# A change to a kernel

A Trainium2 kernel in raw Bass for eight cores. Each change is traced through the code before it is run; then its result is given, and at the end why.

## The inputs

The reference program's inputs, by name, type and shape, before any split over the cores:

~~~text
x: float32 [64, 64, 256]
ctx_2048: float32 [64, 64, 256]
L0_xattn_ln_w: float32 [256]
L0_xattn_ln_b: float32 [256]
L0_xattn_wq: float32 [2048, 256]
L0_xattn_wq_scale: float32 []
L0_xattn_q_in_scale: float32 [256]
L0_xattn_wqx: float32 [2048, 256]
L0_xattn_wqx_scale: float32 []
L0_xattn_qx_in_scale: float32 [256]
L0_xattn_wk: float32 [1024, 256]
L0_xattn_wk_scale: float32 []
L0_xattn_k_in_scale: float32 [256]
L0_xattn_wv: float32 [1024, 256]
L0_xattn_wv_scale: float32 []
L0_xattn_v_in_scale: float32 [256]
L0_xattn_w_kv_x: float32 [2048, 256]
L0_xattn_qln_w: float32 [128]
L0_xattn_qln_b: float32 [128]
L0_xattn_kln_w: float32 [128]
L0_xattn_kln_b: float32 [128]
L0_xattn_qxln_w: float32 [128]
L0_xattn_qxln_b: float32 [128]
L0_xattn_kxln_w: float32 [128]
L0_xattn_kxln_b: float32 [128]
L0_xattn_wproj: float32 [256, 4096]
L0_xattn_proj_w_scale: float32 []
L0_xattn_proj_in_scale: float32 []
L0_xattn_proj_smooth: float32 [4096]
L0_ffn_gate_w: float32 [8, 256]
L0_ffn_w1: float32 [8, 256, 176]
L0_ffn_w3: float32 [8, 256, 176]
L0_ffn_w2: float32 [8, 176, 256]
L0_ffn_sw1: float32 [256, 352]
L0_ffn_sw3: float32 [256, 352]
L0_ffn_sw2: float32 [352, 256]
~~~

## The kernel

This version passes the check below. Parts that the changes do not touch are left out, as marked.

~~~python
from contextlib import ExitStack
import concourse.bass as bass
from concourse import mybir
F32 = mybir.dt.float32
F16 = mybir.dt.float16
BF16 = mybir.dt.bfloat16
U16 = mybir.dt.uint16
ALU = mybir.AluOpType
ACT = mybir.ActivationFunctionType
AX = mybir.AxisListType
RMAX = bass.bass_isa.ReduceOp.max
P = 128
H = 256
KC = H // P
# ... lines 15 to 20 left out
BLK = 512
# ... lines 22 to 36 left out
UP_AT = {(0, "mid"): (0,), (1, "early"): (1,), (1, "mid"): (2,), (1, "late"): (3,), (2, "early"): (4,), (2, "mid"): (5,),
         (3, "early"): (6,)}
DOWN_AT = {(1, "early"): (0,), (1, "mid"): (1,), (1, "late"): (2,), (2, "early"): (3,), (2, "mid"): (4,), (3, "early"): (5,),
           (3, "end"): (6,)}
UP_AT_DRAIN = {(0, "mid"): (0,), (0, "late"): (1,), (1, "fill"): (2,), (1, "mid"): (3,), (1, "late"): (4,), (2, "early"): (5,), (2, "late"): (6,)}
GATE_AT_DRAIN = {(0, "mid"): (0,), (1, "early"): (1,), (1, "mid"): (2,), (1, "late"): (3,), (2, "early"): (4,), (3, "early"): (5, 6)}
TANH_AT_DRAIN = {(0, "mid"): (0,), (1, "early"): (1,), (1, "mid"): (2,), (1, "late"): (3,), (2, "early"): (4,), (2, "mid"): (5,), (3, "early"): (6,)}
DOWN_AT_DRAIN = {(1, "late"): (0,), (2, "early"): (1,), (2, "late"): (2, 3), (3, "end"): (4, 5)}
UP_AT_LAST = {(0, "early"): (0, 1), (0, "mid"): (2,), (0, "late"): (3,), (1, "early"): (4,), (1, "mid"): (5,), (1, "late"): (6,)}
TANH_AT_LAST = UP_AT_LAST
GATE_AT_LAST = {(0, "early"): (0,), (0, "mid"): (1, 2), (0, "late"): (3,), (1, "early"): (4,), (1, "mid"): (5,), (1, "late"): (6,)}
DOWN_AT_LAST = {(1, "early"): (0, 1), (1, "mid"): (2,), (1, "late"): (3,), (2, "late"): (4,), (3, "end"): (5, 6)}
DEPTH = 4
def back(t, j, d):
    return t + (j - d) // 4, (j - d) % 4
def bass_xattn_moe(nc, x, cond, wqT, wkT, wvT, wqxT, wkvT, wprojT, w1T, w3T, w2, gateT, vecs, out):
    es = ExitStack()
    with es:
        def sb(name, shape, dt=F32):
            return es.enter_context(nc.sbuf_tensor(name, shape, dt))
        def sem(name):
            return es.enter_context(nc.semaphore(name))
        w_attn = sb("w_attn", [P, KC, ATTN_COLS], F16)
        w_kv = sb("w_kv", [P, KC, 2048])
        w_proj = sb("w_proj", [P, 32, H], BF16)
        w_up = sb("w_up", [P, 2, KC, 256 * NU])
        w_down = sb("w_down", [P, 2 * NU, H])
# ... lines 64 to 74 left out
        out_scale = sb("out_scale", [P, 1])
# ... lines 76 to 82 left out
        xin = sb("xin", [P, H])
        cin = sb("cin", [P, H])
        xres = sb("xres", [P, H])
# ... lines 86 to 88 left out
        yln = sb("yln", [P, H])
        zln = sb("zln", [P, H])
# ... lines 91 to 100 left out
        minus_mean = sb("minus_mean", [P, 2, 12])
        shift = sb("shift", [P, 2, 12])
        rstd = sb("rstd", [P, 2, 12])
        qkT = sb("qkT", [P, 12, P])
        vals = sb("vals", [P, 4, BLK])
        smax = sb("smax", [P, 8])
        shifted = sb("shifted", [P, 8, 64])
        ex = sb("ex", [P, 8, 64])
# ... lines 109 to 118 stand in the diff
        f_mv = sb("f_mv", [P, 2])
        f_r = sb("f_r", [P, 1])
        xn = sb("xn", [P, H])
        xnT = sb("xnT", [P, 2, KC, P])
        g_col = sb("g_col", [P, 8])
        g_sh = sb("g_sh", [P, E])
        g_ex = sb("g_ex", [P, E])
        g_sc = sb("g_sc", [P, E])
# ... lines 127 to 129 left out
        g_sel = sb("g_sel", [P, E])
        comb = sb("comb", [P, E])
        rest = sb("rest", [P, E])
        comb3 = sb("comb3", [P, 4, 32], BF16)
        combT = sb("combT", [P, P], BF16)
        combs = sb("combs", [P, 2 * NU, P])
        th = sb("th", [P, DEPTH, 2, P])
# ... lines 137 to 143 stand in the diff
        s_wkv = [sem(f"wkv_in{j}") for j in range(2)]
        s_wp = [sem(f"wproj_in{j}") for j in range(4)]
        s_up = sem("wup_in")
        in_abs_ready, in_peak_ready = sem("in_abs_ready"), sem("in_peak_ready")
        const_step = sem("const_step")
        tab_step = sem("tab_step")
        pad_zeroed = sem("pad_zeroed")
        apart = sem("apart")
        x_in, c_in, r_in, out_sent = sem("x_in"), sem("cond_in"), sem("res_in"), sem("out_sent")
        z_transposed, c_transposed = sem("z_transposed"), sem("cond_transposed")
        proj_done, qk_transposed, scores_done = sem("proj_done"), sem("qk_transposed"), sem("scores_done")
        p_transposed, pv_done, o_done = sem("p_transposed"), sem("pv_done"), sem("o_done")
        xn_transposed, gate_done, comb_transposed = sem("xn_transposed"), sem("gate_done"), sem("comb_transposed")
        spread_done, up_done, down_done = sem("spread_done"), sem("up_done"), sem("down_done")
        zT_ready, condT_ready, raw_ready, v_ready = sem("zT_ready"), sem("condT_ready"), sem("raw_ready"), sem("v_ready")
        qkT_ready, exp_done, pT_ready, cat_scaled = sem("qkT_ready"), sem("exp_done"), sem("pT_ready"), sem("cat_scaled")
# ... lines 160 to 163 left out
        stats_done, soft_step, quant_step = sem("stats_done"), sem("soft_step"), sem("quant_step")
        xhat_ready, xhat_act, xhat_pool = sem("xhat_ready"), sem("xhat_act"), sem("xhat_pool")
        o_added, ln2_step, gate_step = sem("o_added"), sem("ln2_step"), sem("gate_step")
        gated, out_ready, comb3_ready = sem("gated"), sem("out_ready"), sem("comb3_ready")
        ln1_pow, ln2_pow, rstd_step, p_ready = sem("ln1_pow"), sem("ln2_pow"), sem("rstd_step"), sem("p_ready")
        x1_kept, act_ready = sem("x1_kept"), sem("act_ready")
        def by(per, t, k):
            return max(0, min(per * t + k, per * TILES))
        def has(t, j=0):
            return 0 <= 4 * t + j < QUADS
# ... lines 174 to 187 left out
        def tanhs(f, j, place):
            if not ffn(f):
                return ()
            return (TANH_AT_LAST if last_tile(f) else TANH_AT_DRAIN if in_drain(f) else UP_AT).get((j, place), ())
        def earlier(u):
            return u + DEPTH * ((NU - 1 - u) // DEPTH)
        def downs(f, j, place):
# ... lines 195 to 202 stand in the diff
            banks = (V_BANK, P_BANK[1], P_BANK[0], H_BANK) if last_tile(f) else (H_BANK, *P_BANK) if in_drain(f) else (H_BANK,)
            return bank[banks[u % len(banks)]]
        def run(eng, step):
            for j in (0, 1, 2, 3):
                step(-1, j)
            for t in range(TILES + 2):
                for j in range(4):
                    step(t, j)
        def spread_to(f, q, a, b):
            where = (T_BANK[0], S_BANK, T_BANK[1], T_BANK[0]) if last_tile(f) else (T_BANK[0], Y_BANK, T_BANK[0], T_BANK[0])
            return bank[where[q]][:, P * a:P * b]
        block = es.enter_context(nc.Block())
        @block.sync
        def _(sp):
            sp.dma_start(vec[:, :], vecs).then_inc(s_vec, 16)
            def load_kv(h):
                for c0 in (512 * h, 1024 + 512 * h):
                    sp.dma_start(w_kv[:, :, c0:c0 + BLK], wkvT[:, c0:c0 + BLK].rearrange("(c p) n -> p c n", p=P))\
                      .then_inc(s_wkv[h], 16)
            sp.dma_start(xin[:, :], x[0:P, :]).then_inc(x_in, 16)
            sp.dma_start(cin[:, :], cond[0:P, :]).then_inc(c_in, 16)
            sp.dma_start(xres[:, :], x[0:P, :]).then_inc(r_in, 16)
            def next_input(t):
                sp.wait_ge(ln1_step, by(6, t, 3))
                sp.dma_start(xin[:, :], x[bass.ts(t + 1, P), :]).then_inc(x_in, 16)
            def condition(t):
# ... lines 229 to 235 stand in the diff
                    condition(t)
                if t < TILES - 1:
                    next_input(t)
                if t < TILES:
                    residual(t)
                sp.wait_ge(out_ready, by(1, t - 2, 1))
                sp.dma_start(out[bass.ts(t - 2, P), :], yout[:, :]).then_inc(out_sent, 16)
            next_input(0)
            sp.wait_ge(s_attn[0], 48)
            sp.wait_ge(s_attn[1], 48)
# ... lines 246 to 248 left out
            sp.dma_start(w_gate[:, :, :], gateT.rearrange("(c p) n -> p c n", p=P)).then_inc(s_wg, 16)
            for w, src in enumerate((w1T, w3T)):
                sp.dma_start(w_up[:, w, :, 0:FI], src.rearrange("(c p) n -> p c n", p=P)).then_inc(s_up, 16)
            next_input(1)
            full = FI // P
            sp.dma_start(w_down[:, 0:full, :], w2[0:full * P, :].rearrange("(c p) n -> p c n", p=P)).then_inc(s_wd, 16)
            sp.dma_start(w_down[0:FI - full * P, full, :], w2[full * P:FI, :]).then_inc(s_wd, 16)
# ... lines 256 to 258 left out
            sp.wait_ge(out_sent, 16 * TILES)
        @block.gpsimd
        def _(pool):
            done = [0]
            def made(instruction):
                instruction.then_inc(const_step, 1)
                done[0] += 1
                pool.wait_ge(const_step, done[0])
# ... lines 267 to 274 left out
            def load_proj(j):
                pool.dma_start(w_proj[:, 8 * j:8 * j + 8, :], wprojT[1024 * j:1024 * j + 1024, :]
                               .rearrange("(c p) n -> p c n", p=P)).then_inc(s_wp[j], 16)
            made(pool.memset(minus_half[:, :], -0.5))
            load_attn(0, TQ, wqT, 0, 1024)
            load_attn(0, TK, wkT, 0, 512)
            def identity(m):
                made(pool.memset(m[:, :], 0.0))
                made(pool.affine_select(out=m[:, :], in_=m[:, :], compare_op=ALU.not_equal, fill=1.0, base=0,
                                        pattern=[[-1, P]], channel_multiplier=1))
            identity(ident)
            def expert_band(q):
                rows = expert_rows[32 * q:32 * q + 32, :]
                made(pool.affine_select(out=rows, in_=rows, compare_op=ALU.is_ge, fill=0.0, base=0,
                                        pattern=[[1, 2 * NU * P]], channel_multiplier=-I))
                made(pool.affine_select(out=rows, in_=rows, compare_op=ALU.is_ge, fill=0.0, base=I - 1,
                                        pattern=[[-1, 2 * NU * P]], channel_multiplier=I))
            def setup_later(t, j):
                if (t, j) == (-1, 0):
                    made(pool.memset(eps_head[:, :, :], P * EPS))
                    pool.wait_ge(ln1_pow, 2)
                    pool.wait_ge(in_abs_ready, 1)
                    pool.partition_all_reduce(in_peak[:, :], in_abs[:, :], P, RMAX).then_inc(in_peak_ready, 1)
                    pool.wait_ge(in_peak_ready, 1)
                if (t, j) == (-1, 1):
                    load_attn(0, TV, wvT, 0, 512)
                    load_self(1)
# ... lines 302 to 309 stand in the diff
                if (t, j) == (0, 2):
                    load_proj(2)
                    load_proj(3)
                if (t, j) == (0, 3):
                    made(pool.memset(expert_rows[:, :], 1.0))
                    expert_band(0)
                if (t, j) == (1, 0):
# ... lines 317 to 322 left out
                if (t, j) == (1, 2):
                    made(pool.memset(tri[:, :, :], 1.0))
                    pool.wait_ge(p_ready, by(4, t, j))
                    made(pool.affine_select(out=tri[:, :, :], in_=tri[:, :, :], compare_op=ALU.is_ge, fill=0.0, base=-1,
                                            pattern=[[1, E], [-1, E]], channel_multiplier=0))
                    made(pool.memset(comb3[:, :, :], 0.0))
                    made(pool.memset(comb3[:, 0, E:NE], 0.5))
            def power(s, dst, src, per, t, k):
                pool.tensor_scalar(dst, src, 1.0, EPS, ALU.mult, ALU.add).then_inc(s, 1)
                pool.wait_ge(s, by(per, t, k + 1))
                pool.tensor_tensor(dst, dst, minus_half[:, 0:1], ALU.pow).then_inc(s, 1)
            def step(t, j):
# ... lines 335 to 351 left out
                if has(t, j):
# ... lines 353 to 355 left out
                    t2, j2 = back(t, j, 2)
                    pool.wait_ge(xhat_ready, by(4, t2, j2 + 1))
                    pool.wait_ge(xhat_act, by(4, t2, j2 + 1))
# ... lines 359 to 383 left out
                t1, j1 = back(t, j, 1)
                if has(t1, j1):
                    pool.wait_ge(exp_done, by(4, t1, j1 + 1))
                    pool.wait_ge(soft_step, by(16, t1, 4 * j1 + 4))
                    t2, j2 = back(t, j, 2)
                    pool.wait_ge(p_transposed, by(4, t2, j2 + 1))
# ... lines 390 to 394 left out
                weigh("late")
                if has(t + 1) and j == 0:
                    pool.wait_ge(ln1_step, by(6, t + 1, 2))
                    pool.sem_inc(apart, 1)
                    power(ln1_pow, ln_r[:, :], ln_mv[:, 1:2], 4, t + 1, 0)
                if has(t + 1) and j == 1:
                    pool.wait_ge(ln1_step, by(6, t + 1, 5))
# ... lines 402 to 408 stand in the diff
                setup_later(t, j)
            run(pool, step)
        @block.scalar
        def _(act):
            act.wait_ge(const_step, 1)
            act.activation(g_ex[:, :], minus_half[:, 0:E], ACT.Exp)
            act.wait_ge(tab_step, 1)
            def step(t, j):
                b = j % 2
                t1, j1 = back(t, j, 1)
                t2, j2 = back(t, j, 2)
                cross1 = j1 >= 2
                def evac_T(blk):
                    ln = (V_KXLN if cross1 else V_KLN) if blk == 0 else (V_QXLN if cross1 else V_QLN)
                    act.wait_ge(qk_transposed, by(12, t1, 3 * j1 + blk + 1))
                    if blk == 0:
                        act.wait_ge(scores_done, by(4, t2, j2 + 1))
                    tb = T_BANK[blk % 2]
                    act.activation(qkT[:, 4 * blk:4 * blk + 4, :].rearrange("p a b -> p (a b)"), bank[tb][:, :],
                                   ACT.Identity, scale=ln_scale[:, (ln - V_QLN) // 2:(ln - V_QLN) // 2 + 1],
                                   bias=vec[:, ln + 1:ln + 2]).then_inc(qkT_ready, 1)
                def evac_raw(blk):
                    act.wait_ge(proj_done, by(16, t, 4 * j + blk + 1))
                    act.wait_ge(qk_transposed, by(12, t2, 3 * j2 + blk + 1))
                    act.activation(raw[:, b, 4 * blk:4 * blk + 4, :].rearrange("p a b -> p (a b)"),
                                   bank[P_BANK[blk % 2]][:, :], ACT.Copy).then_inc(raw_ready, 1)
                def evac_values():
# ... lines 436 to 442 stand in the diff
                    if q == 0:
                        act.wait_ge(act_ready, by(NU, t - 3, NU))
                    n = min(4, 2 * NU - 4 * q)
# ... lines 446 to 460 stand in the diff
                    f = t - 2
                    for u in tanhs(f, j, place):
                        act.wait_ge(up_done, by(NU, f, u + 1))
                        if u >= DEPTH:
                            act.wait_ge(gated, by(14, f, 2 * (u - DEPTH) + 1))
                        else:
                            act.wait_ge(gated, by(14, f - 1, 2 * earlier(u) + 1))
# ... lines 468 to 471 left out
                if has(t1, j1):
# ... lines 473 to 475 left out
                if has(t1, j1):
# ... lines 477 to 479 left out
                if has(t1, j1):
                    evac_T(2)
                if ffn(t - 2) and not last_tile(t - 2) and j == 1:
                    spread_out(1)
                tanh("early")
                if ffn(t - 1) and j == 3:
                    act.wait_ge(xn_transposed, by(1, t - 1, 1))
                    act.wait_ge(up_done, by(NU, t - 3, NU))
                    act.activation(xnT[:, (t - 1) % 2, :, :].rearrange("p c n -> p (c n)"), bank[T_BANK[0]][:, 0:H],
                                   ACT.Copy).then_inc(xnT_ready, 1)
# ... lines 490 to 499 stand in the diff
                    act.wait_ge(xqkv_step, by(8, t, 1))
                    for c in range(KC):
                        last = act.activation(zT[:, c, :], bank[T_BANK[0]][:, c * P:c * P + P], ACT.Identity,
                                              scale=vec[:, V_LNW + c:V_LNW + c + 1], bias=vec[:, V_LNB + c:V_LNB + c + 1])
                    last.then_inc(zT_ready, 1)
                if has(t) and j == 0:
                    act.wait_ge(c_transposed, by(1, t, 1))
# ... lines 507 to 514 stand in the diff
                    act.activation(combT[:, :], bank[T_BANK[1]][:, 0:64].bitcast(BF16), ACT.Copy).then_inc(combT_ready, 1)
                if has(t1, j1):
                    act.wait_ge(soft_step, by(16, t1, 4 * j1 + 2))
                    act.wait_ge(p_ready, by(4, t2, j2 + 1))
# ... lines 519 to 526 stand in the diff
                    spread_out(2)
                tanh("mid")
                if ffn(t - 2) and not last_tile(t - 2) and j == 0:
                    spread_out(0)
                if j == 0:
                    evac_values()
                if ffn(t - 1) and j == 3:
                    act.wait_ge(gate_step, by(17, t - 1, 2))
                    act.activation(g_ex[:, :], g_sh[:, :], ACT.Exp).then_inc(gexp_done, 1)
                if ffn(t - 2) and not last_tile(t - 2) and j == 1:
                    spread_out(2)
                if ffn(t - 2) and j == (1 if last_tile(t - 2) else 2):
                    spread_out(3)
                if has(t, j):
                    act.wait_ge(rstd_step, by(44, t, 11 * j + 11))
                    for h in range(4, 8):
# ... lines 543 to 549 stand in the diff
        def _(dve):
            dve.memset(w_up[:, :, :, FI:256 * NU], 0.0).then_inc(pad_zeroed, 1)
            dve.memset(w_down[96:128, 2 * NU - 1, :], 0.0).then_inc(pad_zeroed, 1)
            dve.wait_ge(s_vec, 16)
            in_scales = vec[:, V_IN:V_IN + 8].rearrange("p (a c) -> p a c", c=KC)
            dve.tensor_reduce(in_abs[:, :], in_scales, AX.X, ALU.max, apply_absolute_value=True).then_inc(in_abs_ready, 1)
            dve.reciprocal(inv_in[:, :], vec[:, V_IN:V_IN + 8])
            dve.reciprocal(inv_smooth[:, :], vec[:, V_SMOOTH:V_SMOOTH + 32])
            dve.tensor_scalar(ln_scale[:, :], vec[:, V_QLN:V_QLN + 8:2], float(P) ** 0.5, None, ALU.mult)
            dve.tensor_tensor(out_scale[:, :], vec[:, V_PW:V_PW + 1], vec[:, V_PI:V_PI + 1], ALU.mult).then_inc(tab_step, 1)
            def tables():
# ... lines 561 to 572 left out
                dve.wait_ge(const_step, 4)
# ... lines 574 to 602 left out
            def quantise(s, t, src, mask, dst, per, k, wait_dst):
# ... lines 604 to 614 left out
                def pull():
                    dve.wait_ge(s, by(per, t, k + 4))
                    wait_dst()
                    dve.tensor_tensor(dst, src, mask, ALU.subtract).then_inc(s, 1)
                return clip, binade, magic, push, pull
            def step(t, j):
                b = j % 2
                t1, j1 = back(t, j, 1)
                t2, j2 = back(t, j, 2)
                t3, j3 = back(t, j, 3)
                flat = "p a b -> p (a b)"
                def nothing():
# ... lines 627 to 637 stand in the diff
                    dve.wait_ge(raw_ready, by(12, t, 3 * j + blk + 1))
                    if blk == 0:
                        dve.wait_ge(rstd_step, by(44, t2, 11 * j2 + 11))
                    for h in range(4 * blk, 4 * blk + 4):
                        last = dve.bn_stats(stats[:, b, h, :], raw[:, b, h, :])
                    if blk == 2:
                        last.then_inc(stats_done, 1)
# ... lines 645 to 652 left out
                def finish(f):
                    dve.wait_ge(down_done, by(NU, f, NU))
                    if not last_tile(f):
                        dve.wait_ge(x1_kept, by(1, f, 1))
                    dve.wait_ge(out_sent, by(16, f - 1, 16))
                    dve.tensor_tensor(yout[:, :], bank[Y_BANK][:, 0:H], (x1 if last_tile(f) else x1keep)[:, :], ALU.add)\
# ... lines 659 to 664 left out
                sc = bank[S_BANK][:, :].rearrange("p (g t) -> p g t", t=64)
                def gate_unit(place):
                    fu = t - 2
                    for u in gates(fu, j, place):
# ... lines 669 to 673 left out
                        gated_u = gu[:, u % DEPTH, :, :].rearrange(flat)
                        dve.scalar_tensor_tensor(gated_u, th[:, u % DEPTH, :, :].rearrange(flat), 1.0, up_bank(fu, u)[:, 0:256],
# ... lines 676 to 683 left out
                def first_inputs():
                    for i, ty in enumerate((TK, TQ, TV)):
                        scaled_input(ty).then_inc(first_in, 1)
                        dve.wait_ge(first_in, 8 * i + 1)
                        for part in quantise(first_in, 0, xs[:, ty].rearrange(flat), xm[:, ty].rearrange(flat),
                                             xq[:, ty].rearrange(flat), 8, 8 * i + 1, nothing):
# ... lines 690 to 699 left out
                if has(t) and j == 0:
                    xclip, xbinade, xmagic, xpush, xpull = quantise(
                        xx_step, t, xs[:, 3].rearrange(flat), xm[:, 3].rearrange(flat),
                        xq[:, 3].rearrange(flat), 8, 1, nothing)
# ... lines 704 to 707 left out
                due = ffn(t - 2) and j == 0
                def rank_greater():
                    if due:
                        dve.wait_ge(gate_step, by(17, t - 2, 5))
                        dve.tensor_tensor(g_gt[:, :, :], sc_f, sc_e, ALU.is_gt).then_inc(gate_step, 1)
                def rank_equal():
                    if due:
# ... lines 715 to 721 stand in the diff
                    if due:
                        dve.wait_ge(gate_step, by(17, t - 2, 8))
                        dve.tensor_tensor(g_gt[:, :, :], g_gt[:, :, :], g_eq[:, :, :], ALU.add).then_inc(gate_step, 1)
                def rank_sum():
                    if due:
                        dve.wait_ge(gate_step, by(17, t - 2, 9))
                        dve.tensor_reduce(g_rank[:, :], g_gt[:, :, :], AX.X, ALU.add).then_inc(gate_step, 1)
# ... lines 729 to 755 left out
                    if due:
                        dve.wait_ge(gate_step, by(17, t - 2, 16))
                        dve.tensor_copy(comb3[:, 1, 0:E], rest[:, :]).then_inc(gate_step, 1)
                def weights_low():
                    if due:
                        dve.wait_ge(gate_step, by(17, t - 2, 17))
                        dve.tensor_tensor(comb3[:, 2, 0:E], rest[:, :], comb3[:, 1, 0:E], ALU.subtract).then_inc(comb3_ready, 1)
# ... lines 763 to 769 stand in the diff
                if routing:
                    dve.wait_ge(ln2_pow, by(2, f, 2))
                    dve.wait_ge(xn_transposed, by(1, f - 1, 1))
                    dve.tensor_scalar(xn[:, :], x1[:, :], f_mv[:, 0:1], f_r[:, :], ALU.subtract, ALU.mult).then_inc(ln2_step, 1)
                rank_ahead()
                magic()
                rank_sum()
# ... lines 777 to 809 left out
                if has(t1, j1):
                    dve.wait_ge(scores_done, by(4, t1, j1 + 1))
                    dve.tensor_reduce(smax[:, :], sc, AX.X, ALU.max).then_inc(soft_step, 1)
                weights_middle()
                if has(t1, j1):
                    dve.wait_ge(soft_step, by(16, t1, 4 * j1 + 1))
                    dve.wait_ge(exp_done, by(4, t2, j2 + 1))
                    dve.tensor_tensor(shifted[:, :, :], sc, smax[:, :].unsqueeze(2).broadcast_to([P, 8, 64]),
                                      ALU.subtract).then_inc(soft_step, 1)
# ... lines 819 to 841 left out
                if has(t1, j1):
                    dve.wait_ge(exp_done, by(4, t1, j1 + 1))
                    dve.wait_ge(p_ready, by(4, t2, j2 + 1))
                    dve.tensor_reduce(rsum[:, :], ex[:, :, :], AX.X, ALU.add).then_inc(soft_step, 1)
# ... lines 846 to 853 left out
                if has(t1, j1):
                    dve.wait_ge(soft_step, by(16, t1, 4 * j1 + 3))
                    dve.reciprocal(rinv[:, :], rsum[:, :]).then_inc(soft_step, 1)
# ... lines 857 to 868 left out
                if routing:
                    dve.wait_ge(gate_step, by(17, f, 3))
                    dve.reciprocal(g_col[:, 2:3], g_col[:, 1:2]).then_inc(gate_step, 1)
                    dve.wait_ge(gate_step, by(17, f, 4))
                    dve.tensor_scalar(g_sc[:, :], g_ex[:, :], g_col[:, 2:3], None, ALU.mult).then_inc(gate_step, 1)
                if ffn(t - 2) and not in_drain(t - 2) and j == 3:
                    finish(t - 2)
# ... lines 876 to 897 stand in the diff
        @block.tensor
        def _(pe):
            pe.wait_ge(const_step, 3)
            def transposes(dst, src, n):
                for i in range(n):
                    last = nc.tensor.transpose(bank[dst][:, i * P:i * P + P], src(i), ident[:, :])
                return last
            def step(t, j):
                b = j % 2
                t1, j1 = back(t, j, 1)
                t2, j2 = back(t, j, 2)
                t3, j3 = back(t, j, 3)
                cross = j >= 2
                def transpose_qk(blk):
                    pe.wait_ge((xhat_ready, xhat_act, xhat_pool)[blk], by(4, t1, j1 + 1))
                    if blk == 0:
                        pe.wait_ge(qkT_ready, by(12, t2, 3 * j2 + 3))
# ... lines 915 to 926 left out
                    elif blk == 1:
                        pe.wait_ge(pT_ready, by(4, t3, j3 + 1))
                    else:
                        pe.wait_ge(qkT_ready, by(12, t1, 3 * j1 + 1))
                    tb = bank[T_BANK[blk % 2]]
                    by_head = tb[:, :].rearrange("p (g b h s) -> p g h b s", g=2, b=2, h=2)
                    for i in range(4):
                        dst = tb[:, i * P:i * P + P] if blk == 0 else by_head[:, i // 2, i % 2]
                        last = nc.tensor.transpose(dst, raw[:, 1 - b, 4 * blk + i, :], ident[:, :])
                    last.then_inc(qk_transposed, 1)
                def project(blk):
                    if blk == 0:
                        pe.wait_ge(raw_ready, by(12, t1, 3 * j1 + 3))
                        if j == 0 and t == 0:
                            pe.wait_ge(first_in, 8)
                        elif j == 0:
# ... lines 943 to 947 left out
                        elif t == 0:
                            pe.wait_ge(s_attn[j], 48)
                    elif blk == 1:
# ... lines 951 to 956 left out
                        pe.wait_ge(v_ready, by(4, t1, j1 + 1))
# ... lines 958 to 961 left out
                    dst = bank[P_BANK[blk % 2]][:, :]
                    if cross and blk in (0, 3):
                        c0 = (1024 if blk == 3 else 0) + 512 * (j % 2)
                        for c in range(KC):
                            last = nc.tensor.matmul(dst, condT[:, c, :], w_kv[:, c, c0:c0 + BLK],
                                                    start=(c == 0), stop=(c == KC - 1))
                    else:
                        h = j % 2
                        ty, c0 = {0: (TK, 512 * h), 3: (TV, 512 * h)}.get(blk, (TX if cross else TQ, 1024 * h + 512 * (blk - 1)))
                        at = QKV_AT[ty] + c0
                        for c in range(KC):
                            for part in range(2):
# ... lines 974 to 991 stand in the diff
                    if last_tile(fu):
                        pe.wait_ge(xnT_ready, by(1, fu, 1))
                        if u in (1, 2, 3):
                            pe.wait_ge(gated, by(14, fu - 1, (12, 10, 14)[u - 1]))
                        elif u > 3:
                            pe.wait_ge(gated, by(14, fu, 2 * (u - 3)))
                    elif u == 0:
                        pe.wait_ge(gate_step, by(17, fu, 2))
                    elif in_drain(fu) and u == 1:
                        pe.wait_ge(raw_ready, by(12, TILES - 1, 12))
                    elif in_drain(fu) and u == 2:
                        pe.wait_ge(v_ready, by(4, TILES - 1, 4))
                    else:
                        pe.wait_ge(gated, by(14, fu, 2 * (u - 2 if in_drain(fu) else u)))
                    for w in range(2):
                        for ch in range(2):
                            dst = up_bank(fu, u)[:, 256 * w + P * ch:256 * w + P * ch + P]
                            at = 256 * u + P * ch
                            for c in range(KC):
                                last = nc.tensor.matmul(dst, w_up[:, w, c, at:at + P], xnT[:, fu % 2, c, :],
                                                        start=(c == 0), stop=(c == KC - 1))
                    last.then_inc(up_done, 1)
                def down(fu, u):
# ... lines 1015 to 1017 left out
                    elif u == 0:
                        pe.wait_ge(combs_ready, by(NB, fu, 2))
                    for ch in range(2):
                        last = nc.tensor.matmul(bank[Y_BANK][:, 0:H], act_ff[:, u % DEPTH, ch, :], w_down[:, 2 * u + ch, :],
                                                start=(u == 0 and ch == 0), stop=(u == NU - 1 and ch == 1))
                    last.then_inc(down_done, 1)
                def spread(q):
                    if q == 0:
                        pe.wait_ge(combT_ready, by(1, t - 2, 1))
                        pe.wait_ge(qkT_ready, by(12, t1, 3 * j1 + 3))
# ... lines 1028 to 1035 stand in the diff
                        pe.wait_ge(combs_ready, by(NB, t - 2, 1))
                        pe.wait_ge(qkT_ready, by(12, t1, 3 * j1 + 3))
                    elif q == 3:
                        pe.wait_ge(combs_ready, by(NB, t - 2, 1 if last_tile(t - 2) else 3))
                        pe.wait_ge(qkT_ready, by(12, t1, 3 * j1 + 3))
                        if has(t + 1):
                            pe.wait_ge(zT_ready, by(1, t + 1, 1))
                    for i in range(4 * q, min(4 * q + 4, 2 * NU)):
# ... lines 1044 to 1046 left out
                def feed(place):
                    for u in ups(t - 2, j, place):
                        up(u)
                    for u in downs(t - 2, j, place):
                        down(t - 2, u)
                if (t, j) == (2, 1):
                    pe.wait_ge(s_wd, 32)
                if (t, j) == (1, 3):
# ... lines 1055 to 1061 stand in the diff
                if has(t1, j1):
                    transpose_qk(0)
                if has(t, j):
                    project(1)
                if has(t1, j1):
                    transpose_qk(1)
                if has(t, j):
                    project(2)
                if has(t1, j1):
                    transpose_qk(2)
                feed("early")
                if ffn(t - 1) and j == 3:
                    pe.wait_ge(ln2_step, by(3, t - 1, 3))
                    pe.wait_ge(combs_ready, by(NB, t - 2, NB))
                    pe.wait_ge(qkT_ready, by(12, t1, 3 * j1 + 3))
                    transposes(T_BANK[0], lambda i: xn[:, i * P:i * P + P], 2).then_inc(xn_transposed, 1)
                if has(t2, j2):
                    pe.wait_ge(p_ready, by(4, t2, j2 + 1))
                    pe.wait_ge(qkT_ready, by(12, t1, 3 * j1 + 2))
# ... lines 1081 to 1088 stand in the diff
                                                    qkT[:, 4 + 2 * g + bt, :],
                                                    qkT[:, g, 64 * bt:64 * bt + 64], start=True, stop=True)
                    last.then_inc(scores_done, 1)
                if has(t + 1) and j == 2:
                    pe.wait_ge(ln1_step, by(6, t + 1, 6))
                    pe.wait_ge(qkT_ready, by(12, t1, 3 * j1 + 3))
                    transposes(T_BANK[0], lambda i: zln[:, i * P:i * P + P], 2).then_inc(z_transposed, 1)
                if has(t, j):
                    project(3)
                if has(t) and j == 0:
                    pe.wait_ge(c_in, by(16, t, 16))
# ... lines 1100 to 1107 stand in the diff
                        pe.wait_ge(gated, by(14, t - 2, 14))
                    for c in range(KC):
                        end = nc.tensor.matmul(logits(t - 1), xnT[:, (t - 1) % 2, c, :], w_gate[:, c, :],
                                                start=(c == 0), stop=(c == KC - 1))
                    end.then_inc(gate_done, 1)
                if ffn(t - 2) and j == 3:
                    feed("end")
                feed("mid")
                if ffn(t - 2) and j == 0:
                    pe.wait_ge(comb3_ready, by(1, t - 2, 1))
                    pe.wait_ge(pT_ready, by(4, t2, j2 + 1))
                    nc.tensor.transpose(bank[T_BANK[1]][:, 0:64].bitcast(BF16), comb3[:, :, :].rearrange("p a b -> p (a b)"),
                                        ident16[:, :]).then_inc(comb_transposed, 1)
# ... lines 1121 to 1135 stand in the diff
                    spread(1)
                    if last_tile(t - 2):
                        spread(2)
# ... lines 1139 to 1147 stand in the diff
    import concourse.bacc as bacc
    from concourse.bass_utils import run_bass_kernel_spmd
    pre = "L0_xattn_"
    ff = "L0_ffn_"
    a = {k: np.asarray(v) for k, v in a.items()}
    def turned(w):
        return np.ascontiguousarray(w.T)
    def inner(w, s):
        return np.ascontiguousarray(np.concatenate([np.transpose(w, (1, 0, 2)).reshape(H, E * I), s], axis=1))
# ... lines 1157 to 1165 left out
    shared = {
# ... lines 1167 to 1169 left out
        "w2": np.ascontiguousarray(np.concatenate([a[ff + "w2"].reshape(E * I, H), a[ff + "sw2"]], axis=0)),
        "gateT": turned(a[ff + "gate_w"]), "vecs": vecs,
    }
    def token_share(v, core):
        return v.reshape(-1, H)[core * TILES * P:(core + 1) * TILES * P]
# ... lines 1175 to 1178 left out
    out = nc.dram_tensor("out", (TILES * P, H), F32, kind="ExternalOutput").ap()
# ... lines 1180 to 1183 left out
~~~

## The check

Each version is built for the chip and then run in the instruction-level simulator with its race detector on. The run must end, and the outputs must be finite and agree with the reference within bounds. A version can fail by a data race, a semaphore race, a deadlock, NaN or inf, wrong values, a read of memory that it has not written, or a refusal by the build. The simulator fills memory that was never written with NaN and refuses most reads of bytes that still belong to an earlier tile.

## Change 1, to the kernel above

~~~diff
--- before.py
+++ after.py
@@ -109,10 +109,10 @@
         rsum = sb("rsum", [P, 8])
         rinv = sb("rinv", [P, 8])
         probs = sb("probs", [P, 4, P])
-        pT = sb("pT", [P, 4, 2, P])
+        pT = sb("pT", [P, 4, P])
         cat = sb("cat", [P, 8, P], BF16)
         catm = sb("catm", [P, 8, P], BF16)
-        catq = sb("catq", [P, 8, P], BF16)
+        catq = sb("catq", [P, 32, P], BF16)
         x1 = sb("x1", [P, H])
         x1keep = sb("x1keep", [P, H])
         f_stat = sb("f_stat", [P, 6])
@@ -137,7 +137,8 @@
         gu = sb("gu", [P, DEPTH, 2, P])
         act_ff = sb("act_ff", [P, DEPTH, 2, P])
         yout = sb("yout", [P, H])
-        bank = [es.enter_context(nc.psum_tensor(f"bank{i}", [P, 512], F32)) for i in range(8)]
+        banks = es.enter_context(nc.psum_tensor("bank", [P, 8, 512], F32))
+        bank = [banks[:, i, :] for i in range(8)]
         P_BANK, T_BANK, S_BANK, V_BANK, H_BANK, Y_BANK = (0, 1), (2, 3), 4, 5, 6, 7
         s_vec, s_wd, s_wg = sem("vec_in"), sem("wdown_in"), sem("wgate_in")
         s_attn = [sem(f"wattn_in{j}") for j in range(4)]
@@ -195,8 +196,8 @@
             if not ffn(f):
                 return ()
             return (DOWN_AT_LAST if last_tile(f) else DOWN_AT_DRAIN if in_drain(f) else DOWN_AT).get((j, place), ())
-        def values_bank(t, half):
-            return bank[Y_BANK if half and t < 2 else V_BANK]
+        def value_heads(lc):
+            return banks[:, S_BANK:V_BANK + 1, 64 * lc:64 * lc + 64]
         def logits(f):
             return bank[S_BANK][:, 0:E] if last_tile(f) else bank[H_BANK][:, 256:256 + E]
         def up_bank(f, u):
@@ -229,7 +230,7 @@
                 sp.wait_ge(c_transposed, by(1, t - 1, 1))
                 sp.dma_start(cin[:, :], cond[bass.ts(t, P), :]).then_inc(c_in, 16)
             def residual(t):
-                sp.wait_ge(o_added, by(4, t - 1, 4))
+                sp.wait_ge(o_added, by(1, t - 1, 1))
                 sp.dma_start(xres[:, :], x[bass.ts(t, P), :]).then_inc(r_in, 16)
             def tile_loads(t):
                 if t < TILES:
@@ -302,8 +303,6 @@
                 if (t, j) == (-1, 2):
                     load_attn(2, TX, wqxT, 0, 1024)
                     load_attn(3, TX, wqxT, 1024, 1024)
-                if (t, j) == (0, 0):
-                    made(pool.memset(pT[:, :, :, :], 0.0))
                 if (t, j) == (0, 1):
                     load_proj(0)
                     load_proj(1)
@@ -402,7 +401,7 @@
                     pool.sem_inc(apart, 1)
                     power(ln1_pow, ln_r[:, :], ln_mv[:, 1:2], 4, t + 1, 2)
                 if ffn(t - 1) and not last_tile(t - 1) and j == 3:
-                    pool.wait_ge(o_added, by(4, t - 1, 4))
+                    pool.wait_ge(o_added, by(1, t - 1, 1))
                     pool.wait_ge(out_ready, by(1, t - 2, 1))
                     pool.sem_inc(apart, 1)
                     pool.tensor_copy(x1keep[:, :], x1[:, :]).then_inc(x1_kept, 1)
@@ -436,7 +435,7 @@
                     if not has(t, j):
                         return
                     act.wait_ge(proj_done, by(16, t, 4 * j + 4))
-                    act.wait_ge(pv_done, by(8, t - 1, 2 * j + 2))
+                    act.wait_ge(pv_done, by(4, t - 1, j + 1))
                     sc = sigma[:, TV:TV + 1] if j < 2 else 1.0
                     act.activation(vals[:, j, :], bank[P_BANK[1]][:, :], ACT.Copy, scale=sc).then_inc(v_ready, 1)
                 def spread_out(q):
@@ -446,15 +445,14 @@
                     act.wait_ge(spread_done, by(NB, t - 2, q + 1))
                     act.activation(combs[:, 4 * q:4 * q + n, :].rearrange("p c n -> p (c n)"),
                                    spread_to(t - 2, q, 0, n), ACT.Copy).then_inc(combs_ready, 1)
-                def scale_cat(half):
+                def scale_cat():
                     if not has(t2, j2):
                         return
-                    act.wait_ge(pv_done, by(8, t2, 2 * j2 + half + 1))
+                    act.wait_ge(pv_done, by(4, t2, j2 + 1))
                     t3, j3 = back(t, j, 3)
                     act.wait_ge(quant_step, by(20, t3, 5 * j3 + 5))
-                    for i in range(4):
-                        lc = 4 * half + i
-                        last = act.activation(cat[:, lc, :], values_bank(t, half)[:, i * P:i * P + P], ACT.Copy,
+                    for lc in range(8):
+                        last = act.activation(cat[:, lc, :].rearrange("p (b s) -> p b s", b=2), value_heads(lc), ACT.Copy,
                                               scale=inv_smooth[:, 8 * j2 + lc:8 * j2 + lc + 1])
                     last.then_inc(cat_scaled, 1)
                 def tanh(place):
@@ -490,10 +488,9 @@
                 if has(t2, j2):
                     act.wait_ge(p_transposed, by(4, t2, j2 + 1))
                     t3, j3 = back(t, j, 3)
-                    act.wait_ge(pv_done, by(8, t3, 2 * j3 + 2))
-                    tb = bank[T_BANK[1]][:, :].rearrange("p (g n) -> p g n", g=4)
-                    act.activation(pT[0:64, :, 0, :], tb[0:64], ACT.Copy)
-                    act.activation(pT[64:128, :, 1, :], tb[64:128], ACT.Copy).then_inc(pT_ready, 1)
+                    act.wait_ge(pv_done, by(4, t3, j3 + 1))
+                    act.activation(pT[:, :, :].rearrange("p g n -> p (g n)"), bank[T_BANK[1]][:, :], ACT.Copy)\
+                       .then_inc(pT_ready, 1)
                 if has(t + 1) and j == 2:
                     act.wait_ge(z_transposed, by(1, t + 1, 1))
                     act.wait_ge(xx_step, by(8, t, 1))
@@ -507,8 +504,6 @@
                     act.wait_ge(proj_done, by(16, t - 1, 16))
                     act.activation(condT[:, :, :].rearrange("p c n -> p (c n)"), bank[T_BANK[0]][:, 0:H],
                                    ACT.Copy).then_inc(condT_ready, 1)
-                if j == 0:
-                    scale_cat(0)
                 if ffn(t - 2) and j == 0:
                     act.wait_ge(comb_transposed, by(1, t - 2, 1))
                     act.wait_ge(spread_done, by(NB, t - 3, NB))
@@ -519,8 +514,6 @@
                     act.activation(ex[:, :, :], shifted[:, :, :], ACT.Exp, scale=SCALE).then_inc(exp_done, 1)
                 if j > 0:
                     evac_values()
-                if j > 0:
-                    scale_cat(0)
                 if last_tile(t - 2) and j == 0:
                     spread_out(0)
                     spread_out(1)
@@ -543,7 +536,7 @@
                         last = act.activation(raw[:, b, h, :], raw[:, b, h, :], ACT.Identity, scale=rstd[:, b, h:h + 1],
                                               bias=shift[:, b, h:h + 1])
                     last.then_inc(xhat_act, 1)
-                scale_cat(1)
+                scale_cat()
                 tanh("late")
             run(act, step)
         @block.vector
@@ -627,11 +620,10 @@
                     return None
                 clip = binade = magic = push = pull = nothing
                 if has(t3, j3):
-                    t4, j4 = back(t, j, 4)
                     clip, binade, magic, push, pull = quantise(
                         quant_step, t3, cat[:, :, :].rearrange(flat), catm[:, :, :].rearrange(flat),
-                        catq[:, :, :].rearrange(flat), 20, 5 * j3,
-                        lambda: dve.wait_ge(o_done, by(4, t4, j4 + 1)))
+                        catq[:, 8 * j3:8 * j3 + 8, :].rearrange(flat), 20, 5 * j3,
+                        lambda: dve.wait_ge(o_done, by(1, t3 - 1, 1)))
                 def head_stats(blk):
                     if not has(t, j):
                         return
@@ -715,7 +707,7 @@
                         dve.tensor_tensor(g_eq[:, :, :], sc_f, sc_e, ALU.is_equal).then_inc(gate_step, 1)
                 def rank_before():
                     if due:
-                        dve.wait_ge(const_step, 18)
+                        dve.wait_ge(const_step, 17)
                         dve.wait_ge(gate_step, by(17, t - 2, 7))
                         dve.tensor_tensor(g_eq[:, :, :], g_eq[:, :, :], tri[:, :, :], ALU.mult).then_inc(gate_step, 1)
                 def rank_ahead():
@@ -763,7 +755,7 @@
                 rank_greater()
                 rank_equal()
                 if has(t3, j3):
-                    dve.wait_ge(cat_scaled, by(8, t3, 2 * j3 + 2))
+                    dve.wait_ge(cat_scaled, by(4, t3, j3 + 1))
                 clip()
                 rank_before()
                 binade()
@@ -876,22 +868,17 @@
                 xpull()
                 xhi()
                 xlo()
-                if has(t3, j3):
-                    dve.wait_ge(o_done, by(4, t3, j3 + 1))
-                    if j3 == 0:
-                        dve.wait_ge(r_in, by(16, t3, 16))
-                    else:
-                        dve.wait_ge(o_added, by(4, t3, j3))
-                    if j3 == 3:
-                        dve.wait_ge(x1_kept, by(1, t3 - 1, 1))
-                    dst = x1 if j3 == 3 else xres
-                    dve.scalar_tensor_tensor(dst[:, :], bank[S_BANK][:, 0:H], out_scale[:, :], xres[:, :],
+                if has(t3) and j3 == 3:
+                    dve.wait_ge(o_done, by(1, t3, 1))
+                    dve.wait_ge(r_in, by(16, t3, 16))
+                    dve.wait_ge(x1_kept, by(1, t3 - 1, 1))
+                    dve.scalar_tensor_tensor(x1[:, :], bank[S_BANK][:, 0:H], out_scale[:, :], xres[:, :],
                                              ALU.mult, ALU.add).then_inc(o_added, 1)
                 gate_unit("late")
                 if last_tile(t - 2) and j == 3:
                     finish(t - 2)
                 if ffn(f) and j == 2:
-                    dve.wait_ge(o_added, by(4, f, 4))
+                    dve.wait_ge(o_added, by(1, f, 1))
                     dve.wait_ge(ln2_pow, by(2, f - 1, 1))
                     norm_stats(ln2_step, 3, f, 0, x1, f_stat, f_mv)
             run(dve, step)
@@ -974,18 +961,18 @@
                                 last = nc.tensor.matmul(dst, xp[:, ty, part, c, :], w_attn[:, c, at:at + BLK],
                                                         start=(c == 0 and part == 0), stop=(c == KC - 1 and part == 1))
                     last.then_inc(proj_done, 1)
-                def values(half):
-                    if half == 0:
-                        pe.wait_ge(pT_ready, by(4, t2, j2 + 1))
-                        pe.wait_ge(v_ready, by(4, t2, j2 + 1))
-                        pe.wait_ge(cat_scaled, by(8, t3, 2 * j3 + 2))
-                    else:
-                        pe.wait_ge(cat_scaled, by(8, t2, 2 * j2 + (0 if t < 2 else 1)))
-                    for i in range(2):
-                        g = 2 * half + i
-                        last = nc.tensor.matmul(values_bank(t, half)[:, 256 * i:256 * i + 256], vals[:, j2, g * P:g * P + P],
-                                                pT[:, g, :, :].rearrange("p b (h s) -> p h b s", h=2),
-                                                start=True, stop=True)
+                def values():
+                    pe.wait_ge(pT_ready, by(4, t2, j2 + 1))
+                    pe.wait_ge(v_ready, by(4, t2, j2 + 1))
+                    pe.wait_ge(cat_scaled, by(4, t3, j3 + 1))
+                    pe.wait_ge(soft_step, by(16, t1, 4 * j1 + 2))
+                    if j3 == 3:
+                        pe.wait_ge(o_added, by(1, t3, 1))
+                    for g in range(4):
+                        for b in range(2):
+                            rows = slice(64 * b, 64 * b + 64)
+                            last = nc.tensor.matmul(bank[S_BANK + b][:, P * g:P * g + P], vals[rows, j2, g * P:g * P + P],
+                                                    pT[rows, g, :], start=True, stop=True)
                     last.then_inc(pv_done, 1)
                 def up(u):
                     fu = t - 2
@@ -1028,8 +1015,6 @@
                         pe.wait_ge(xnT_ready, by(1, t - 2, 1))
                         if has(t):
                             pe.wait_ge(condT_ready, by(1, t, 1))
-                    elif q == 1 and t == 2:
-                        pe.wait_ge(cat_scaled, by(8, 1, 4))
                     elif q == 1 and not last_tile(t - 2):
                         pe.wait_ge(out_ready, by(1, t - 3, 1))
                     elif q == 2 and not last_tile(t - 2):
@@ -1055,7 +1040,7 @@
                     pe.wait_ge(s_wg, 16)
                 if (t, j) == (2, 0):
                     pe.wait_ge(s_up, 32)
-                    pe.wait_ge(const_step, 18)
+                    pe.wait_ge(const_step, 17)
                     pe.wait_ge(pad_zeroed, 2)
                 if has(t, j):
                     project(0)
@@ -1081,8 +1066,8 @@
                     transposes(T_BANK[1], lambda i: probs[:, i, :], 4).then_inc(p_transposed, 1)
                 if has(t1, j1):
                     pe.wait_ge(qkT_ready, by(12, t1, 3 * j1 + 3))
-                    t4, j4 = back(t, j, 4)
-                    pe.wait_ge(o_added, by(4, t4, j4 + 1))
+                    pe.wait_ge(cat_scaled, by(4, t3, j3 + 1))
+                    pe.wait_ge(o_added, by(1, t3 - 1, 1))
                     for g in range(4):
                         for bt in range(2):
                             last = nc.tensor.matmul(bank[S_BANK][:, P * g + 64 * bt:P * g + 64 * bt + 64],
@@ -1100,8 +1085,6 @@
                     pe.wait_ge(qkT_ready, by(12, t1, 3 * j1 + 3))
                     transposes(T_BANK[0], lambda i: cin[:, i * P:i * P + P], 2).then_inc(c_transposed, 1)
                 feed("fill")
-                if has(t2, j2):
-                    values(0)
                 if ffn(t - 1) and j == 3:
                     pe.wait_ge(xnT_ready, by(1, t - 1, 1))
                     if not last_tile(t - 1):
@@ -1121,15 +1104,16 @@
                 if ffn(t - 2) and not last_tile(t - 2) and j == 1:
                     spread(2)
                 if has(t2, j2) and j == 3:
-                    values(1)
-                if has(t3, j3):
-                    pe.wait_ge(quant_step, by(20, t3, 5 * j3 + 5))
+                    values()
+                if has(t3) and j3 == 3:
+                    pe.wait_ge(quant_step, by(20, t3, 20))
                     if t3 == 0:
-                        pe.wait_ge(s_wp[j3], 16)
+                        for q in range(4):
+                            pe.wait_ge(s_wp[q], 16)
                     pe.wait_ge(soft_step, by(16, t1, 4 * j1 + 2))
-                    for i in range(8):
-                        last = nc.tensor.matmul(bank[S_BANK][:, 0:H], catq[:, i, :], w_proj[:, 8 * j3 + i, :],
-                                                start=(i == 0), stop=(i == 7))
+                    for i in range(32):
+                        last = nc.tensor.matmul(bank[S_BANK][:, 0:H], catq[:, i, :], w_proj[:, i, :],
+                                                start=(i == 0), stop=(i == 31))
                     last.then_inc(o_done, 1)
                 if ffn(t - 2) and j == 0:
                     spread(0)
@@ -1139,9 +1123,12 @@
                         down(t - 3, NU - 1)
                 if ffn(t - 2) and j == (1 if last_tile(t - 2) else 2):
                     spread(3)
+                if j == 2:
+                    feed("late")
                 if has(t2, j2) and j != 3:
-                    values(1)
-                feed("late")
+                    values()
+                if j != 2:
+                    feed("late")
             run(pe, step)
 def kernel(**a):
     import numpy as np
~~~

### Trace

1. The diff in order.
 - `pT` becomes [P,4,P]; `catq` becomes [P,32,P] BF16.
 - Eight PSUM tensors become one `banks` [P,8,512], with `bank[i]` as slices of it.
 - `values_bank` gives way to `value_heads`, over S_BANK(4) and V_BANK(5).
 - SP and Pool: `o_added` now counts 1 per tile. The pT memset is gone, so `const_step` waits go 18→17.
 - ACT: `pv_done` counts 4 per tile. One `scale_cat` of 8 heads runs at the step's end. The pT copy is one instruction.
 - DVE: catq slots `8*j3`; `cat_scaled` counts 4 per tile; one `o_added` per tile, from S_BANK and xres to x1.
 - PE: `values()` has 8 matmuls with K=64; the spread wait at t==2 is dropped; score waits change; one 32-matmul projection at j3==3; feed("late") precedes values when j==2.

2. Space. catq grows 2048→8192 bytes and pT shrinks 4096→2048, so the net is +4096 per partition. Several `sb` lines are left out, so the total cannot be formed. PSUM is 8*512*4 = 16384 bytes, exactly the size of PSUM, with each `bank[i]` on a 2 KiB bank. `up_bank` has a local `banks`, which hides the outer name only inside that function; `value_heads` sees the tensor. `bank[T_BANK[1]][:, 0:64].bitcast(BF16)` now slices an access pattern; the old code did that too with `tb[0:64]`. The form is usable.

3. Layout of values. Does the narrower pT give the same numbers? Before, rows 0-63 sat in b=0 and rows 64-127 in b=1 with zeros elsewhere, contracted over 128 rows. Now `vals[rows, j2, ...]` and `pT[rows, g, :]` contract 64 rows of one b. Output columns are (h,s) at 128g+64h+s = 64*(2g+h)+s in bank 4+b. `value_heads(lc)` reads `64*lc` in both banks as [P,2,64], and cat is written as (b s). For lc=3, that is g=1, h=1, column 192 = 128+64. It matches, and the zeros are no longer needed, so the memset has no reader left.

4. Legality. Both operands start at partition 0 or 64, both F32, K=64, M=128, N=128, and an output of 512 bytes stays in one bank. The Trainium skill's PSUM page warns that two row tiles must not write one bank together. Here rows 0-63 always go to bank 4 and rows 64-127 to bank 5, so the row tiles are separated. Each matmul has start=True and is complete in itself, so bits cleared by the next one hurt nothing. `scale_cat` reads two banks in one ACTIVATE; the Advanced Details page allows reading several PSUM banks in one instruction. The scale is a [P,1] column, and the output is in SBUF.

5. S_BANK before values. It is shared by scores, values and projection. Number the quads and steps: at step s, scores of s-1, values of s-2, projection if s-3 ends a tile. Values after scores: `soft_step, by(16, t1, 4*j1+2)` covers the `smax` and `shifted` reads. At t=0, j=2, that is by(16,0,6)=6: quad 1's second increment is number 6. `exp_done` is no increment of it. At t=TILES, j=1 the count clamps to 16*TILES, which step (TILES,0) supplies. No gap.

6. Scores at the next step wait for `cat_scaled, by(4, t3, j3+1)`, the quad whose values were written one step before. At (0,3), t3=0, j3=0 gives 1, as needed. At (0,2) no values exist yet; are quad 0's scores still being read when quad 1's are written? PE first transposes probs behind `p_ready, by(4, t2, j2+1)` = 1, which follows quad 0's softmax. Ordered.

7. Projection. It runs at j=2, with t3=t-1. `quant_step` = 20 per tile implies quad 3's `cat_scaled`, so ACT has left S_BANK; `soft_step` covers DVE. After it, values at j=2 meet `if j3 == 3` and wait `o_added, by(1, t3, 1)`: at t=1 that is 1. Scores at (1,3) have t3=1, and by(1,0,1)=1. At t=TILES, j=2 no values follow; the next S_BANK writer is `logits` of the last tile at j=3, behind `xnT_ready`, hence xn, x1 and `o_added`. Accumulation start at i=0, stop at i=31, nothing between.

8. V_BANK. Values wait for `cat_scaled` of t3, the previous quad. `up_bank` uses it only for the last tile at t=TILES+1, long after the last `scale_cat` at (TILES,1), and behind `xnT_ready`. Y_BANK no longer holds values, so the dropped t==2 wait has no hazard to guard; `out_ready, by(1, -1, 1)` is 0 there.

9. Cycles. PE values at j=2 need DVE's `o_added`. DVE reaches it after reads fed by project, early and mid ups, all issued earlier by PE. ACT's end-of-step `scale_cat` waits for values, but DVE in this step needs only `cat_scaled` of t3. ACT's exp, pT copy and `spread_out(3)` all precede `scale_cat`; PE issues spread(3) before values. DVE's gate_unit("late") stands after the add, and ACT's tanh("late") after `scale_cat`; ups fed late wait only for earlier gated units. The moved feed("late") at j=2: `UP_AT` and `DOWN_AT` have no (2,"late"), and the drain's (2,"late") entries meet no values if the drain is t=TILES; `in_drain` is left out. Even otherwise, up 6 waits gated 8, units 0 to 3, gated by (1,"late"). No cycle appears on the printed lines.

10. Reuse of buffers. pT copy waits `pv_done, by(4, t3, j3+1)`, the last reader. vals slot j waits by(4,t-1,j+1), four quads back. cat waits quant 5*j3+5. catq slot 0 of tile 1 waits `o_done` 1, all 32 reads of tile 0. All 32 blocks are written before quant_step 20, and `w_proj[:, i, :]` with i=8*j3+lc keeps the pairing. All four `s_wp` are awaited for tile 0.

11. Residual. xres is now read once; `residual(t)` waits `o_added` = t, after that read, and DVE waits `r_in` 16*(t3+1). x1 is guarded by `x1_kept`; norm_stats waits by(1,f,1). Pool's copy waits by(1,t-1,1), an add in step (t,2), before its (t,3).

12. const_step. Printed `made` calls: minus_half 1, ident 2, eps 1 give 4, so the DVE wait for 4 precedes the removed one. Then expert_rows and band 0 make 7, three more bands 13 if the hidden lines hold them, tri and comb3 17. That agrees with 17. Any further wait in left-out lines is unseen.

13. Weighing. Counts, layouts and bank handovers close. The riskiest new access is values writing S_BANK between scores and projection; `soft_step`, `o_added` and the scores' `cat_scaled` wait close it. What remains is left-out lines and total space. The forecast is a pass.

Verdict before the run: it passes the check (chance of passing: 82 in 100).

### Result

The version passed the check. It also gave the right result on a Trainium2 chip.

## Why change 1 passed

A near version deadlocked:

~~~text
DeadlockException: Deadlock detected!
simulate(): machine quiescent with 38 timeline(s) still parked — deadlock:
  Core 0: DVE waits for PE, PE waits for DVE.
  Core 0: DVE is stuck at I-2091 (TensorReduce, kernel.py:804): scores_done (Sem128) is 5 and must be >= 6. PE I-3415 (Matmult, kernel.py:1073) would add 1, but comes 7 instructions after I-3408, where PE is stuck; 10 more instructions would add to it.
  Core 0: PE is stuck at
~~~

From that version to this one:

~~~diff
--- before.py
+++ after.py
@@ -1068,5 +1068,5 @@
                     pe.wait_ge(qkT_ready, by(12, t1, 3 * j1 + 3))
                     pe.wait_ge(cat_scaled, by(4, t3, j3 + 1))
-                    pe.wait_ge(o_added, by(1, t3, 1) if j3 == 3 else by(1, t3 - 1, 1))
+                    pe.wait_ge(o_added, by(1, t3 - 1, 1))
                     for g in range(4):
                         for bt in range(2):
~~~

The scores, the values and the output projection share `bank[S_BANK]`, and the place that breaks most easily is the scores' wait in a j == 2 step. At (1,2), t3 = 0 and j3 = 3. The scores wait for `by(1, t3 - 1, 1)` = 0, so PE passes. Later in that step PE issues the 32 projection matmuls, and DVE adds them. `values()` then waits for `by(1, t3, 1)` = 1, and the scores of (1,3) wait for 1 as well, so the bank is not overwritten before the add has read it.

The near version asked for `by(1, t3, 1)` = 1 already at the scores of (1,2). That count needs `o_done`, whose projection stands behind those scores in PE's own stream. DVE needs `scores_done` = 6, which is `by(4, 1, 2)`, the scores of exactly that step, for a `TensorReduce` that precedes its add. The message agrees: the count is 5, and PE is stuck at I-3408, 7 instructions before I-3415, which fits the first of the eight score matmuls. The text breaks off before naming PE's semaphore, but the `o_added` wait is the only line that differs, and with it changed the deadlock is gone. The rule comes from the code and the message: an engine's wait cannot be met by work that depends on its own later instructions.

The trace in hindsight. Steps 7 and 9 decided it: the handover through `o_added`, and DVE's add reached after reads that PE has already fed. They did not evaluate the scores' own wait at (1,2), which is 0 and must not be 1; the near version fails there.

Step 9 is false in "ups fed late wait only for earlier gated units". `UP_AT_DRAIN` feeds up 1 at (0, "late"), and in the drain that up waits for `raw_ready`, `by(12, TILES - 1, 12)`.

Step 12 rested on left-out lines for the count from 7 to 13, step 9 on the left-out body of `in_drain`, and step 2 left the total space open. The result settles the space, the slicing of `banks` and the absence of a deadlock in this run. The chip run gave the right result too.

To carry over. When a shared PSUM bank's drain moves to once per tile, evaluate each wait on it at the step where the drain itself is issued, and check that nothing ahead of the producer in the same engine's stream waits for that count.
